# A change to a kernel

A Trainium2 kernel in Tile for eight cores. Each change is traced through the code before it is run; then its result is given, and at the end why.

## The inputs

From the reference program:

~~~python
kernel_name = 'mk_adj_resnorm_d2_adj_r2_e39ee8'
~~~

The reference program's inputs, by name, type and shape, before any split over the cores:

~~~text
x: bfloat16 [4096, 128]
adj: bfloat16 [4096, 4096]
L0_gnn_d_list: bfloat16 [3, 4096]
L0_gnn_weight: bfloat16 [128, 128]
L0_gnn_filt: bfloat16 [3, 4096]
L0_gnn_bias: bfloat16 [128]
L1_gnn_W_in: bfloat16 [128, 128]
L1_gnn_W_out: bfloat16 [128, 128]
~~~

## The kernel

This version passes the check below.

~~~python
import concourse.bass as bass
from concourse import mybir
F32 = mybir.dt.float32
BF = mybir.dt.bfloat16
ACTF = mybir.ActivationFunctionType
ALU = mybir.AluOpType
AX = mybir.AxisListType
GROUPS = [list(range(8))]
EPS = 1e-5
def input_shard_spec():
    return {}
def kernel(tc, ins, outs):
    nc = tc.nc
    x, adj = ins["x"], ins["adj"]
    w0, wi, wo = ins["L0_gnn_weight"], ins["L1_gnn_W_in"], ins["L1_gnn_W_out"]
    dl, fl, bias = ins["L0_gnn_d_list"], ins["L0_gnn_filt"], ins["L0_gnn_bias"]
    out = outs[0]
    adj_own = adj.rearrange("(q c b a e) j -> c q b a e j", q=4, c=8, b=2, a=32, e=2)
    x_own = x.rearrange("(q c b a e) f -> c q a b (e f)", q=4, c=8, b=2, a=32, e=2)
    x_all = x.rearrange("(q w a e) f -> q a w (e f)", q=4, w=16, a=32, e=2)
    dl_own = dl.rearrange("r (q c b a e) -> c q a r b e", q=4, c=8, b=2, a=32, e=2)
    fl_own = fl.rearrange("r (q c b a e) -> c q a r b e", q=4, c=8, b=2, a=32, e=2)
    out_v = out.rearrange("(q c b a e) f -> b q a c (e f)", q=4, c=8, b=2, a=32, e=2)
    with (
        tc.sbuf_pool(name="sb", bufs=1) as sb,
        tc.sbuf_pool(name="tmp", bufs=2) as tmp,
        tc.psum_pool(name="ps1", bufs=2) as ps1,
        tc.psum_pool(name="ps2", bufs=1) as ps2,
        tc.psum_pool(name="ps3", bufs=3) as ps3,
    ):
        L = [sb.tile([128, 4, 1024], BF, name=f"L{k}") for k in range(4)]
        AT = sb.tile([128, 16, 16, 32], F32, name="AT")
        AN = sb.tile([128, 4, 4096], BF, name="AN")
        X = sb.tile([128, 16, 258], BF, name="X")
        XO = sb.tile([128, 4, 128], BF, name="XO")
        Tm = sb.tile([128, 4, 128], BF, name="Tm")
        Tall = sb.tile([128, 8, 4, 128], BF, name="Tall")
        X1b = sb.tile([128, 4, 128], BF, name="X1b")
        X1f = sb.tile([128, 4, 128], F32, name="X1f")
        X1all = sb.tile([128, 8, 4, 128], BF, name="X1all")
        Qp = sb.tile([128, 8, 520], BF, name="Qp")
        Qall = sb.tile([128, 8, 520], BF, name="Qall")
        W0 = sb.tile([128, 128], BF, name="W0")
        WI = sb.tile([128, 128], BF, name="WI")
        WO = sb.tile([128, 128], BF, name="WO")
        BI = sb.tile([128, 128], BF, name="BI")
        D = sb.tile([128, 3, 4], BF, name="D")
        FL = sb.tile([128, 3, 4], BF, name="FL")
        S = sb.tile([128, 4], F32, name="S")
        XB = sb.tile([128, 4, 128], F32, name="XB")
        G = sb.tile([128, 512], BF, name="G")
        P3 = sb.tile([128, 512], BF, name="P3")
        rdeg = sb.tile([128, 4], F32, name="rdeg")
        cdeg = sb.tile([128, 4], F32, name="cdeg")
        degp = sb.tile([128, 32], F32, name="degp")
        Fm = sb.tile([128, 4, 128], BF, name="Fm")
        Fall = sb.tile([128, 8, 4, 128], BF, name="Fall")
        eps = sb.tile([128, 1], F32, name="eps")
        pid_s = nc.sync.partition_id()
        pid_a = nc.scalar.partition_id()
        pid_g = nc.gpsimd.partition_id()
        nc.vector.memset(eps[:], EPS)
        nc.vector.memset(X[:, :, 0:1], 1.0)
        nc.vector.memset(X[:, :, 257:258], 1.0)
        for q in range(4):
            nc.sync.dma_start(
                out=L[0][32 * q : 32 * q + 32, :, :],
                in_=adj_own[bass.ds(pid_s, 1), :, 0, :, 0, 1024 * q : 1024 * q + 1024].rearrange("o q a j -> a (o q) j"),
            )
        for q in range(4):
            nc.scalar.dma_start(out=X[32 * q : 32 * q + 32, :, 1:257], in_=x_all[q])
        for k in range(1, 4):
            eng, pid = (nc.sync, pid_s) if k != 2 else (nc.scalar, pid_a)
            for q in range(4):
                eng.dma_start(
                    out=L[k][32 * q : 32 * q + 32, :, :],
                    in_=adj_own[bass.ds(pid, 1), :, k // 2, :, k % 2, 1024 * q : 1024 * q + 1024].rearrange(
                        "o q a j -> a (o q) j"
                    ),
                )
        nc.gpsimd.dma_start(out=W0[:], in_=w0[:, :])
        nc.gpsimd.dma_start(out=WI[:], in_=wi[:, :])
        nc.gpsimd.dma_start(out=WO[:], in_=wo[:, :])
        nc.gpsimd.dma_start(out=BI[:], in_=bias[:].unsqueeze(0).to_broadcast([128, 128]))
        for q in range(4):
            s = slice(32 * q, 32 * q + 32)
            for r in range(3):
                nc.gpsimd.dma_start(out=D[s, r, :].rearrange("p (b e) -> p b e", b=2), in_=dl_own[bass.ds(pid_g, 1), q, :, r].rearrange("o a b e -> (o a) b e"))
                nc.gpsimd.dma_start(out=FL[s, r, :].rearrange("p (b e) -> p b e", b=2), in_=fl_own[bass.ds(pid_g, 1), q, :, r].rearrange("o a b e -> (o a) b e"))
            nc.gpsimd.dma_start(
                out=XO[s, :, :].rearrange("p (b e) f -> p b (e f)", b=2),
                in_=x_own[bass.ds(pid_g, 1), q].rearrange("o a b f -> (o a) b f"),
            )
        for q in range(4):
            eng, pid = (nc.sync, pid_s) if q % 2 == 0 else (nc.scalar, pid_a)
            for b in range(2):
                eng.dma_start(
                    out=AN[32 * q : 32 * q + 32, 2 * b : 2 * b + 2, :],
                    in_=adj_own[bass.ds(pid, 1), q, b].rearrange("o a e j -> (o a) e j"),
                )
        t3 = tmp.tile([128, 3, 4], F32, name="t3")
        nc.vector.tensor_tensor(out=t3[:], in0=D[:], in1=D[:], op=ALU.mult)
        nc.vector.tensor_tensor(out=t3[:], in0=t3[:], in1=FL[:], op=ALU.mult)
        nc.vector.tensor_reduce(out=S[:], in_=t3[:].rearrange("p r k -> p k r"), axis=AX.X, op=ALU.add)
        nc.vector.tensor_tensor(
            out=XB[:], in0=XO[:], in1=BI[:].unsqueeze(1).to_broadcast([128, 4, 128]), op=ALU.add
        )
        ATb = AT[:].rearrange("p w k c -> p w (k c)").bitcast(BF).rearrange("p w (i e) -> p w e i", e=2)
        def transpose_block(k):
            for q in range(4):
                nc.vector.transpose(
                    out=AT[:, :, 4 * k + q, :],
                    in_=L[k][:, q, :].bitcast(F32).rearrange("p (w a) -> p w a", a=32),
                )
        with tc.collective(
            replica_groups=GROUPS,
            shared_outs=[Tall[:], X1all[:], Qall[:], Fall[:]],
            sems=8,
        ) as cc:
            sems = cc.sems
            for k in range(4):
                transpose_block(k)
                acc = ps1.tile([128, 512], F32, name="acc")
                for w in range(16):
                    for e in range(2):
                        nc.tensor.matmul(
                            acc[:, e : e + 129],
                            lhsT=ATb[:, w, e, 128 * k : 128 * k + 128],
                            rhs=X[:, w, 129 * e : 129 * e + 129],
                            skip_group_check=True,
                            start=(w == 0 and e == 0),
                            stop=(w == 15 and e == 1),
                        )
                nc.scalar.activation(out=Tm[:, k, :], in_=acc[:, 1:129], func=ACTF.Copy, scale=S[:, k : k + 1])
                nc.vector.tensor_reduce(
                    out=rdeg[:, k : k + 1],
                    in_=acc[:, 0:258].rearrange("p (t s) -> p s t", s=129)[:, 0, :],
                    axis=AX.X,
                    op=ALU.add,
                )
                cc.remote_dma_broadcast_einops(
                    Tall[:, :, k, :], Tm[:, k, :], remote_sem=sems[k], repeat="R p f -> S p R f"
                )
                cc.wait_inc(sems[k], 16, acquire=[Tall[:, :, k, :]])
            nc.vector.tensor_reduce(
                out=degp[:].rearrange("p (w e) -> p w e", e=2), in_=ATb, axis=AX.X, op=ALU.add
            )
            nc.vector.tensor_copy(
                out=Qp[:].bitcast(F32)[:, :, 256:260], in_=degp[:].rearrange("p (s k) -> p s k", s=8)
            )
            ups = ps2.tile([128, 512], F32, name="ups")
            n = 0
            for k in range(4):
                for c in range(8):
                    nc.tensor.matmul(
                        ups[:],
                        lhsT=Tall[:, c, k, :],
                        rhs=ATb[:, 2 * c + k // 2, k % 2, :],
                        start=(n == 0),
                        stop=(n == 31),
                    )
                    n += 1
            nc.vector.tensor_copy(out=G[:], in_=ups[:])
            def layernorm(src, dst_b, dst_f):
                st = tmp.tile([128, 6], F32, name="st")
                mv = tmp.tile([128, 2], F32, name="mv")
                sd = tmp.tile([128, 1], F32, name="sd")
                rs = tmp.tile([128, 1], F32, name="rs")
                nc.vector.bn_stats(out=st[:], in_=src)
                nc.vector.bn_aggr(out=mv[:], in_=st[:])
                nc.scalar.activation(out=sd[:], in_=mv[:, 1:2], func=ACTF.Sqrt, bias=eps[:])
                nc.vector.reciprocal(out=rs[:], in_=sd[:])
                nc.vector.tensor_scalar(
                    out=dst_b, in0=src, scalar1=mv[:, 0:1], scalar2=rs[:], op0=ALU.subtract, op1=ALU.mult
                )
                if dst_f is not None:
                    nc.vector.tensor_scalar(
                        out=dst_f, in0=src, scalar1=mv[:, 0:1], scalar2=rs[:], op0=ALU.subtract, op1=ALU.mult
                    )
            zps = ps2.tile([128, 4, 128], F32, name="zps")
            for k in range(4):
                nc.tensor.matmul(
                    zps[:, k, :], lhsT=G[:, 128 * k : 128 * k + 128], rhs=W0[:], start=True, stop=True
                )
            for k in range(4):
                h = tmp.tile([128, 128], F32, name="h")
                nc.vector.tensor_tensor(out=h[:], in0=zps[:, k, :], in1=XB[:, k, :], op=ALU.add)
                layernorm(h[:], X1b[:, k, :], X1f[:, k, :])
            cc.remote_dma_broadcast_einops(X1all[:], X1b[:], remote_sem=sems[4], repeat="R p k f -> S p R k f")
            cc.wait_inc(sems[4], 16, acquire=[X1all[:]])
            for c in range(8):
                qps = ps3.tile([128, 512], F32, name="qps")
                for k in range(4):
                    nc.tensor.matmul(
                        qps[:],
                        lhsT=X1b[:, k, :],
                        rhs=AN[:, k, :].rearrange("p (q c r) -> p c q r", q=4, c=8)[:, c],
                        start=(k == 0),
                        stop=(k == 3),
                    )
                if c % 2 == 0:
                    nc.scalar.copy(out=Qp[:, c, 0:512].rearrange("p (b e q a) -> p b e q a", b=2, e=2, q=4), in_=qps[:].rearrange("p (q b a e) -> p b e q a", q=4, b=2, a=32))
                else:
                    nc.vector.tensor_copy(out=Qp[:, c, 0:512].rearrange("p (b e q a) -> p b e q a", b=2, e=2, q=4), in_=qps[:].rearrange("p (q b a e) -> p b e q a", q=4, b=2, a=32))
            cc.remote_dma_broadcast_einops(Qall[:], Qp[:], remote_sem=sems[5], rearrange="R p S f -> S p R f")
            cc.wait_inc(sems[5], 16, acquire=[Qall[:]])
            pps = ps2.tile([128, 512], F32, name="ups")
            n = 0
            for k in range(4):
                for c in range(8):
                    nc.tensor.matmul(
                        pps[:],
                        lhsT=X1all[:, c, k, :],
                        rhs=ATb[:, 2 * c + k // 2, k % 2, :],
                        start=(n == 0),
                        stop=(n == 31),
                    )
                    n += 1
            nc.scalar.copy(out=P3[:], in_=pps[:])
            nc.vector.tensor_reduce(
                out=cdeg[:], in_=Qall[:].bitcast(F32)[:, :, 256:260].rearrange("p s k -> p k s"), axis=AX.X, op=ALU.add
            )
            for dg in (rdeg, cdeg):
                z = tmp.tile([128, 4], F32, name="z")
                nc.vector.tensor_scalar(out=z[:], in0=dg[:], scalar1=0.0, scalar2=None, op0=ALU.is_le)
                g = tmp.tile([128, 4], F32, name="g")
                nc.vector.tensor_scalar(out=g[:], in0=dg[:], scalar1=0.0, scalar2=None, op0=ALU.is_gt)
                nc.vector.tensor_tensor(out=g[:], in0=g[:], in1=dg[:], op=ALU.mult)
                nc.vector.tensor_tensor(out=g[:], in0=g[:], in1=z[:], op=ALU.add)
                nc.vector.reciprocal(out=dg[:], in_=g[:])
            for k in range(4):
                b, e = k // 2, k % 2
                ops = ps3.tile([128, 2, 128], F32, name="qps")
                qp = ops[:, 0, :]
                for r in range(8):
                    lhs = Qall[:, r, 128 * k : 128 * k + 128]
                    nc.tensor.matmul(qp, lhsT=lhs, rhs=WO[:], start=(r == 0), stop=(r == 7))
                y = tmp.tile([128, 128], F32, name="y")
                nc.vector.scalar_tensor_tensor(
                    out=y[:], in0=qp, scalar=cdeg[:, k : k + 1], in1=X1f[:, k, :], op0=ALU.mult, op1=ALU.add
                )
                ips = ps1.tile([128, 512], F32, name="acc")
                nc.tensor.matmul(
                    ips[:, 0:128], lhsT=P3[:, 128 * k : 128 * k + 128], rhs=WI[:], start=True, stop=True
                )
                nc.vector.scalar_tensor_tensor(
                    out=y[:], in0=ips[:, 0:128], scalar=rdeg[:, k : k + 1], in1=y[:], op0=ALU.mult, op1=ALU.add
                )
                layernorm(y[:], Fm[:, k, :], None)
                if e == 1:
                    sl = slice(2 * b, 2 * b + 2)
                    cc.remote_dma_broadcast_einops(
                        Fall[:, :, sl, :], Fm[:, sl, :], remote_sem=sems[6 + b], repeat="R p k f -> S p R k f"
                    )
                    cc.wait_inc(sems[6 + b], 16, acquire=[Fall[:, :, sl, :]])
                    for q in range(4):
                        (nc.sync if q % 2 else nc.scalar).dma_start(
                            out=out_v[b, q],
                            in_=Fall[32 * q : 32 * q + 32, :, sl, :].rearrange("p c e f -> p c (e f)"),
                        )
~~~

## The check

Each version is built for the chip and then run in the instruction-level simulator with its race detector on. The run must end, and the outputs must be finite and agree with the reference within bounds. A version can fail by a data race, a semaphore race, a deadlock, NaN or inf, wrong values, a read of memory that it has not written, or a refusal by the build. The simulator fills memory that was never written with NaN and refuses most reads of bytes that still belong to an earlier tile. Tile gives a tile its slot at its first write; tiles of one tag take their slots in the order in which the code first writes them, while other ready work may be reordered; a deadlock over slots is found when the kernel is built. The race detector takes semaphore waits and drains, with what follows from them, as order. Queue order serves between TensorE's matmuls and transposes, except in the row-tile case below; on another engine it does not order a compute instruction's write after an earlier compute instruction's read, whatever the distance. It also counts as data races, when nothing orders them, two engines on one PSUM bank and 32-partition quadrant, reads included; two matmuls from different row tiles of one tiling mode into one bank and quadrant; and two Pool instructions in which different Q7 cores both read or both write the same 16 partitions, the cores being counted from each operand's start partition. A wait on an engine's compute instruction covers its earlier compute instructions. Most reads of SBUF or PSUM bytes last written under another tensor's name are refused, padding included.

## Change 1, to the kernel above

~~~diff
--- before.py
+++ after.py
@@ -1,10 +1,12 @@
 import concourse.bass as bass
 from concourse import mybir
+from concourse.masks import make_identity
 F32 = mybir.dt.float32
 BF = mybir.dt.bfloat16
 ACTF = mybir.ActivationFunctionType
 ALU = mybir.AluOpType
 AX = mybir.AxisListType
+ET = mybir.EngineType
 GROUPS = [list(range(8))]
 EPS = 1e-5
 def input_shard_spec():
@@ -18,109 +20,175 @@
     adj_own = adj.rearrange("(q c b a e) j -> c q b a e j", q=4, c=8, b=2, a=32, e=2)
     x_own = x.rearrange("(q c b a e) f -> c q a b (e f)", q=4, c=8, b=2, a=32, e=2)
     x_all = x.rearrange("(q w a e) f -> q a w (e f)", q=4, w=16, a=32, e=2)
-    dl_own = dl.rearrange("r (q c b a e) -> c q a r b e", q=4, c=8, b=2, a=32, e=2)
-    fl_own = fl.rearrange("r (q c b a e) -> c q a r b e", q=4, c=8, b=2, a=32, e=2)
-    out_v = out.rearrange("(q c b a e) f -> b q a c (e f)", q=4, c=8, b=2, a=32, e=2)
+    dl_own = dl.rearrange("r (q c s) -> c (r q) s", q=4, c=8)
+    fl_own = fl.rearrange("r (q c s) -> c (r q) s", q=4, c=8)
+    out_v = out.rearrange("(q c b a e) f -> b e q a c f", q=4, c=8, b=2, a=32, e=2)
     with (
         tc.sbuf_pool(name="sb", bufs=1) as sb,
-        tc.sbuf_pool(name="tmp", bufs=2) as tmp,
-        tc.psum_pool(name="ps1", bufs=2) as ps1,
-        tc.psum_pool(name="ps2", bufs=1) as ps2,
-        tc.psum_pool(name="ps3", bufs=3) as ps3,
+        tc.sbuf_pool(name="tmp", bufs=3) as tmp,
+        tc.psum_pool(name="ps", bufs=1) as ps,
     ):
+        def bank(n, shape=(128, 512), dt=F32):
+            return ps.tile(list(shape), dt, name=f"bank{n}", tag=f"bank{n}")
         L = [sb.tile([128, 4, 1024], BF, name=f"L{k}") for k in range(4)]
         AT = sb.tile([128, 16, 16, 32], F32, name="AT")
         AN = sb.tile([128, 4, 4096], BF, name="AN")
         X = sb.tile([128, 16, 258], BF, name="X")
         XO = sb.tile([128, 4, 128], BF, name="XO")
-        Tm = sb.tile([128, 4, 128], BF, name="Tm")
-        Tall = sb.tile([128, 8, 4, 128], BF, name="Tall")
-        X1b = sb.tile([128, 4, 128], BF, name="X1b")
+        Tm = [sb.tile([128, 128], BF, name=f"Tm{k}") for k in range(4)]
+        Tall = [sb.tile([128, 8, 128], BF, name=f"Tall{k}") for k in range(4)]
+        X1b = sb.tile([128, 4, 130], BF, name="X1b")
         X1f = sb.tile([128, 4, 128], F32, name="X1f")
-        X1all = sb.tile([128, 8, 4, 128], BF, name="X1all")
-        Qp = sb.tile([128, 8, 520], BF, name="Qp")
-        Qall = sb.tile([128, 8, 520], BF, name="Qall")
+        X1T = sb.tile([128, 4, 128], BF, name="X1T")
+        Ym = [sb.tile([128, 2, 128], BF, name=f"Ym{h}") for h in range(2)]
+        Yall = [sb.tile([128, 8, 2, 128], BF, name=f"Yall{h}") for h in range(2)]
+        Qp = [sb.tile([128, 8, 130], BF, name=f"Qp{q}") for q in range(4)]
+        Qall = [sb.tile([128, 8, 130], BF, name=f"Qall{q}") for q in range(4)]
+        QT = sb.tile([128, 4, 4, 32], BF, name="QT")
+        Y1 = sb.tile([128, 4, 128], F32, name="Y1")
         W0 = sb.tile([128, 128], BF, name="W0")
         WI = sb.tile([128, 128], BF, name="WI")
         WO = sb.tile([128, 128], BF, name="WO")
-        BI = sb.tile([128, 128], BF, name="BI")
-        D = sb.tile([128, 3, 4], BF, name="D")
-        FL = sb.tile([128, 3, 4], BF, name="FL")
+        BI = sb.tile([1, 128], BF, name="BI")
+        ones1 = sb.tile([1, 128], BF, name="ones1")
+        ones12 = sb.tile([12, 1], F32, name="ones12")
+        ident = sb.tile([128, 128], BF, name="ident")
+        D = sb.tile([12, 128], BF, name="D")
+        FL = sb.tile([12, 128], BF, name="FL")
+        V = sb.tile([12, 128], F32, name="V")
+        V2 = sb.tile([12, 2, 2, 4, 32], F32, name="V2")
+        M4 = sb.tile([12, 4], F32, name="M4")
         S = sb.tile([128, 4], F32, name="S")
-        XB = sb.tile([128, 4, 128], F32, name="XB")
-        G = sb.tile([128, 512], BF, name="G")
-        P3 = sb.tile([128, 512], BF, name="P3")
+        G = [sb.tile([128, 256], BF, name=f"G{h}") for h in range(2)]
         rdeg = sb.tile([128, 4], F32, name="rdeg")
-        cdeg = sb.tile([128, 4], F32, name="cdeg")
-        degp = sb.tile([128, 32], F32, name="degp")
-        Fm = sb.tile([128, 4, 128], BF, name="Fm")
-        Fall = sb.tile([128, 8, 4, 128], BF, name="Fall")
+        Fm = [sb.tile([128, 128], BF, name=f"Fm{k}") for k in range(4)]
+        Fall = [sb.tile([128, 8, 128], BF, name=f"Fall{k}") for k in range(4)]
         eps = sb.tile([128, 1], F32, name="eps")
-        pid_s = nc.sync.partition_id()
-        pid_a = nc.scalar.partition_id()
-        pid_g = nc.gpsimd.partition_id()
-        nc.vector.memset(eps[:], EPS)
-        nc.vector.memset(X[:, :, 0:1], 1.0)
-        nc.vector.memset(X[:, :, 257:258], 1.0)
-        for q in range(4):
-            nc.sync.dma_start(
-                out=L[0][32 * q : 32 * q + 32, :, :],
-                in_=adj_own[bass.ds(pid_s, 1), :, 0, :, 0, 1024 * q : 1024 * q + 1024].rearrange("o q a j -> a (o q) j"),
+        dmy = sb.tile([128, 1], F32, name="dmy")
+        ATb = AT[:].rearrange("p w k c -> p w (k c)").bitcast(BF).rearrange("p w (i e) -> p w e i", e=2)
+        def recip_deg(dst, deg, n):
+            z = tmp.tile([128, n], F32, name="z")
+            g = tmp.tile([128, n], F32, name="g")
+            nc.vector.tensor_scalar(out=z[:], in0=deg, scalar1=0.0, scalar2=None, op0=ALU.is_le)
+            nc.vector.scalar_tensor_tensor(out=g[:], in0=deg, scalar=0.0, in1=z[:], op0=ALU.max, op1=ALU.add)
+            nc.vector.reciprocal(out=dst, in_=g[:])
+        def normalize_stats(srcs):
+            n = len(srcs)
+            st = tmp.tile([128, n, 6], F32, name="st")
+            mv = tmp.tile([128, n, 2], F32, name="mv")
+            sd = tmp.tile([128, n], F32, name="sd")
+            rs = tmp.tile([128, n], F32, name="rs")
+            for m, src in enumerate(srcs):
+                nc.vector.bn_stats(out=st[:, m, :], in_=src)
+            for m in range(n):
+                nc.vector.bn_aggr(out=mv[:, m, :], in_=st[:, m, :])
+            nc.scalar.activation(out=sd[:], in_=mv[:, :, 1], func=ACTF.Sqrt, bias=eps[:])
+            nc.vector.reciprocal(out=rs[:], in_=sd[:])
+            return mv, rs
+        with (
+            tc.manual_schedule(engines={ET.PE, ET.DVE, ET.Activation, ET.SP, ET.Pool}),
+            tc.collective(
+                replica_groups=GROUPS,
+                shared_outs=[t[:] for t in (*Tall, *Yall, *Qall, *Fall)],
+                sems=14,
+            ) as cc,
+        ):
+            sems = cc.sems
+            n_sent = [0]
+            def send(dst, src, **pattern):
+                sem = sems[n_sent[0]]
+                n_sent[0] += 1
+                inc = cc.remote_dma_broadcast_einops(dst[:], src, remote_sem=sem, **pattern)
+                cc.wait_inc(sem, inc, acquire=[dst[:]])
+            for q in range(4):
+                nc.scalar.dma_start(out=X[32 * q : 32 * q + 32, :, 1:257], in_=x_all[q])
+            pid_s = nc.sync.partition_id()
+            for k in range(4):
+                parts = 2 if k == 3 else 1
+                n = 1024 // parts
+                for j0 in range(0, 1024, n):
+                    for q in range(4):
+                        nc.sync.dma_start(
+                            out=L[k][32 * q : 32 * q + 32, :, j0 : j0 + n],
+                            in_=adj_own[
+                                bass.ds(pid_s, 1), :, k // 2, :, k % 2, 1024 * q + j0 : 1024 * q + j0 + n
+                            ].rearrange("o q a j -> a (o q) j"),
+                        )
+            pid_g = nc.gpsimd.partition_id()
+            nc.gpsimd.dma_start(out=D[:], in_=dl_own[bass.ds(pid_g, 1)].rearrange("o r s -> (o r) s"))
+            nc.gpsimd.dma_start(out=FL[:], in_=fl_own[bass.ds(pid_g, 1)].rearrange("o r s -> (o r) s"))
+            make_identity(nc, ident[:])
+            for q in range(4):
+                nc.gpsimd.dma_start(
+                    out=XO[32 * q : 32 * q + 32, :, :].rearrange("p (b e) f -> p b (e f)", b=2),
+                    in_=x_own[bass.ds(pid_g, 1), q].rearrange("o a b f -> (o a) b f"),
+                )
+            nc.gpsimd.dma_start(out=W0[:], in_=w0[:, :])
+            nc.gpsimd.dma_start(out=BI[:], in_=bias[:].unsqueeze(0))
+            nc.gpsimd.dma_start(out=WI[:], in_=wi[:, :])
+            nc.gpsimd.dma_start(out=WO[:], in_=wo[:, :])
+            for h in range(2):
+                for b in range(2):
+                    for q in range(4):
+                        nc.sync.dma_start(
+                            out=AN[32 * q : 32 * q + 32, 2 * b : 2 * b + 2, 2048 * h : 2048 * h + 2048],
+                            in_=adj_own[bass.ds(pid_s, 1), q, b, :, :, 2048 * h : 2048 * h + 2048].rearrange(
+                                "o a e j -> (o a) e j"
+                            ),
+                        )
+            nc.vector.memset(X[:, :, 0:1], 1.0)
+            nc.vector.memset(X[:, :, 257:258], 1.0)
+            nc.vector.memset(eps[:], EPS)
+            nc.vector.memset(ones1[:], 1.0)
+            nc.vector.memset(ones12[:], 1.0)
+            nc.vector.memset(X1b[:, :, 128:130], 1.0)
+            nc.scalar.activation(out=dmy[:], in_=eps[:], func=ACTF.Sqrt, bias=eps[:])
+            nc.vector.tensor_tensor(out=V[:], in0=D[:], in1=D[:], op=ALU.mult)
+            nc.vector.tensor_tensor(out=V[:], in0=V[:], in1=FL[:], op=ALU.mult)
+            nc.vector.tensor_reduce(
+                out=M4[:], in_=ident[0:12, 0:12].rearrange("p (r q) -> p q r", r=3), axis=AX.X, op=ALU.add
             )
-        for q in range(4):
-            nc.scalar.dma_start(out=X[32 * q : 32 * q + 32, :, 1:257], in_=x_all[q])
-        for k in range(1, 4):
-            eng, pid = (nc.sync, pid_s) if k != 2 else (nc.scalar, pid_a)
             for q in range(4):
-                eng.dma_start(
-                    out=L[k][32 * q : 32 * q + 32, :, :],
-                    in_=adj_own[bass.ds(pid, 1), :, k // 2, :, k % 2, 1024 * q : 1024 * q + 1024].rearrange(
-                        "o q a j -> a (o q) j"
-                    ),
-                )
-        nc.gpsimd.dma_start(out=W0[:], in_=w0[:, :])
-        nc.gpsimd.dma_start(out=WI[:], in_=wi[:, :])
-        nc.gpsimd.dma_start(out=WO[:], in_=wo[:, :])
-        nc.gpsimd.dma_start(out=BI[:], in_=bias[:].unsqueeze(0).to_broadcast([128, 128]))
-        for q in range(4):
-            s = slice(32 * q, 32 * q + 32)
-            for r in range(3):
-                nc.gpsimd.dma_start(out=D[s, r, :].rearrange("p (b e) -> p b e", b=2), in_=dl_own[bass.ds(pid_g, 1), q, :, r].rearrange("o a b e -> (o a) b e"))
-                nc.gpsimd.dma_start(out=FL[s, r, :].rearrange("p (b e) -> p b e", b=2), in_=fl_own[bass.ds(pid_g, 1), q, :, r].rearrange("o a b e -> (o a) b e"))
-            nc.gpsimd.dma_start(
-                out=XO[s, :, :].rearrange("p (b e) f -> p b (e f)", b=2),
-                in_=x_own[bass.ds(pid_g, 1), q].rearrange("o a b f -> (o a) b f"),
-            )
-        for q in range(4):
-            eng, pid = (nc.sync, pid_s) if q % 2 == 0 else (nc.scalar, pid_a)
-            for b in range(2):
-                eng.dma_start(
-                    out=AN[32 * q : 32 * q + 32, 2 * b : 2 * b + 2, :],
-                    in_=adj_own[bass.ds(pid, 1), q, b].rearrange("o a e j -> (o a) e j"),
-                )
-        t3 = tmp.tile([128, 3, 4], F32, name="t3")
-        nc.vector.tensor_tensor(out=t3[:], in0=D[:], in1=D[:], op=ALU.mult)
-        nc.vector.tensor_tensor(out=t3[:], in0=t3[:], in1=FL[:], op=ALU.mult)
-        nc.vector.tensor_reduce(out=S[:], in_=t3[:].rearrange("p r k -> p k r"), axis=AX.X, op=ALU.add)
-        nc.vector.tensor_tensor(
-            out=XB[:], in0=XO[:], in1=BI[:].unsqueeze(1).to_broadcast([128, 4, 128]), op=ALU.add
-        )
-        ATb = AT[:].rearrange("p w k c -> p w (k c)").bitcast(BF).rearrange("p w (i e) -> p w e i", e=2)
-        def transpose_block(k):
-            for q in range(4):
-                nc.vector.transpose(
-                    out=AT[:, :, 4 * k + q, :],
-                    in_=L[k][:, q, :].bitcast(F32).rearrange("p (w a) -> p w a", a=32),
-                )
-        with tc.collective(
-            replica_groups=GROUPS,
-            shared_outs=[Tall[:], X1all[:], Qall[:], Fall[:]],
-            sems=8,
-        ) as cc:
-            sems = cc.sems
-            for k in range(4):
-                transpose_block(k)
-                acc = ps1.tile([128, 512], F32, name="acc")
+                nc.vector.tensor_scalar(
+                    out=V2[:, :, :, q, :],
+                    in0=V[:].rearrange("p (b a e) -> p b e a", b=2, e=2),
+                    scalar1=M4[:, q : q + 1],
+                    scalar2=None,
+                    op0=ALU.mult,
+                )
+            sps = bank(3, (128, 4))
+            for k in range(4):
+                nc.tensor.matmul(
+                    sps[:, k : k + 1],
+                    lhsT=V2[:, k // 2, k % 2].rearrange("p q a -> p (q a)"),
+                    rhs=ones12[:],
+                    start=True,
+                    stop=True,
+                )
+            nc.vector.tensor_copy(out=S[:], in_=sps[:])
+            ups = [bank(2, (128, 256)), bank(4, (128, 256))]
+            n_mm = [0, 0]
+            def pass2(k, lo, hi):
+                h = lo // 256
+                for c in range(8):
+                    nc.tensor.matmul(
+                        ups[h][:, lo - 256 * h : hi - 256 * h],
+                        lhsT=Tall[k][:, c, :],
+                        rhs=ATb[:, 2 * c + k // 2, k % 2, lo:hi],
+                        start=(n_mm[h] == 0),
+                        stop=(k == 3 and c == 7),
+                        skip_group_check=True,
+                    )
+                    n_mm[h] += 1
+            for k in range(4):
+                for wq in range(4):
+                    nc.vector.transpose(
+                        out=AT[:, 4 * wq : 4 * wq + 4, 4 * k : 4 * k + 4, :].rearrange("p w k c -> p k w c"),
+                        in_=L[k][:, :, 256 * wq : 256 * wq + 256]
+                        .bitcast(F32)
+                        .rearrange("p q (w a) -> p q w a", a=32),
+                    )
+                acc = bank(k % 2)
                 for w in range(16):
                     for e in range(2):
                         nc.tensor.matmul(
@@ -131,130 +199,191 @@
                             start=(w == 0 and e == 0),
                             stop=(w == 15 and e == 1),
                         )
-                nc.scalar.activation(out=Tm[:, k, :], in_=acc[:, 1:129], func=ACTF.Copy, scale=S[:, k : k + 1])
+                nc.scalar.activation(out=Tm[k][:], in_=acc[:, 1:129], func=ACTF.Copy, scale=S[:, k : k + 1])
+                send(Tall[k], Tm[k][:], repeat="R p f -> S p R f")
+                dg = tmp.tile([128, 1], F32, name="dg")
                 nc.vector.tensor_reduce(
-                    out=rdeg[:, k : k + 1],
+                    out=dg[:],
                     in_=acc[:, 0:258].rearrange("p (t s) -> p s t", s=129)[:, 0, :],
                     axis=AX.X,
                     op=ALU.add,
                 )
-                cc.remote_dma_broadcast_einops(
-                    Tall[:, :, k, :], Tm[:, k, :], remote_sem=sems[k], repeat="R p f -> S p R f"
-                )
-                cc.wait_inc(sems[k], 16, acquire=[Tall[:, :, k, :]])
-            nc.vector.tensor_reduce(
-                out=degp[:].rearrange("p (w e) -> p w e", e=2), in_=ATb, axis=AX.X, op=ALU.add
-            )
-            nc.vector.tensor_copy(
-                out=Qp[:].bitcast(F32)[:, :, 256:260], in_=degp[:].rearrange("p (s k) -> p s k", s=8)
-            )
-            ups = ps2.tile([128, 512], F32, name="ups")
-            n = 0
-            for k in range(4):
-                for c in range(8):
-                    nc.tensor.matmul(
-                        ups[:],
-                        lhsT=Tall[:, c, k, :],
-                        rhs=ATb[:, 2 * c + k // 2, k % 2, :],
-                        start=(n == 0),
-                        stop=(n == 31),
-                    )
-                    n += 1
-            nc.vector.tensor_copy(out=G[:], in_=ups[:])
-            def layernorm(src, dst_b, dst_f):
-                st = tmp.tile([128, 6], F32, name="st")
-                mv = tmp.tile([128, 2], F32, name="mv")
-                sd = tmp.tile([128, 1], F32, name="sd")
-                rs = tmp.tile([128, 1], F32, name="rs")
-                nc.vector.bn_stats(out=st[:], in_=src)
-                nc.vector.bn_aggr(out=mv[:], in_=st[:])
-                nc.scalar.activation(out=sd[:], in_=mv[:, 1:2], func=ACTF.Sqrt, bias=eps[:])
-                nc.vector.reciprocal(out=rs[:], in_=sd[:])
-                nc.vector.tensor_scalar(
-                    out=dst_b, in0=src, scalar1=mv[:, 0:1], scalar2=rs[:], op0=ALU.subtract, op1=ALU.mult
-                )
-                if dst_f is not None:
+                recip_deg(rdeg[:, k : k + 1], dg[:], 1)
+                if k == 1:
+                    pass2(0, 0, 256)
+                elif k == 2:
+                    pass2(1, 0, 256)
+                    pass2(0, 256, 384)
+                    pass2(1, 256, 384)
+                elif k == 3:
+                    pass2(0, 384, 512)
+                    pass2(1, 384, 512)
+                    pass2(2, 0, 256)
+                    pass2(2, 256, 512)
+            zps = [bank(3, (128, 2, 128)), bank(5, (128, 2, 128))]
+            for h in range(2):
+                nc.tensor.matmul(
+                    zps[h][:].rearrange("p k f -> p (k f)"),
+                    lhsT=ident[:],
+                    rhs=XO[:, 2 * h : 2 * h + 2, :].rearrange("p k f -> p (k f)"),
+                    start=True,
+                    stop=False,
+                    skip_group_check=True,
+                )
+                for m in range(2):
+                    nc.tensor.matmul(
+                        zps[h][:, m, :], lhsT=ones1[:], rhs=BI[:], start=False, stop=False, skip_group_check=True
+                    )
+            for h in range(2):
+                pass2(3, 256 * h, 256 * h + 256)
+            for h in range(2):
+                nc.scalar.copy(out=G[h][:], in_=ups[h][:])
+                for m in range(2):
+                    nc.tensor.matmul(
+                        zps[h][:, m, :],
+                        lhsT=G[h][:, 128 * m : 128 * m + 128],
+                        rhs=W0[:],
+                        start=False,
+                        stop=True,
+                        skip_group_check=True,
+                    )
+            def p3out_bank(n):
+                return bank(n, (128, 3, 129))
+            def p3out(tile, q, c0, k, start):
+                for c in range(c0, min(c0 + 3, 8)):
+                    nc.tensor.matmul(
+                        tile[:, c - c0, :],
+                        lhsT=AN[:, k, 1024 * q + 128 * c : 1024 * q + 128 * c + 128],
+                        rhs=X1b[:, k, 0:129],
+                        start=start and c == c0,
+                        stop=(k == 3),
+                        skip_group_check=True,
+                    )
+            def p3out_evac(tile, q, c0, eng):
+                n = min(3, 8 - c0)
+                if eng is nc.scalar:
+                    nc.scalar.copy(out=Qp[q][:, c0 : c0 + n, 0:129], in_=tile[:, 0:n, :])
+                else:
+                    nc.vector.tensor_copy(out=Qp[q][:, c0 : c0 + n, 0:129], in_=tile[:, 0:n, :])
+            h0 = {}
+            tps = {}
+            for h in range(2):
+                mv, rs = normalize_stats([zps[h][:, m, :] for m in range(2)])
+                nmr = tmp.tile([128, 2], F32, name="nmr")
+                for m in range(2):
                     nc.vector.tensor_scalar(
-                        out=dst_f, in0=src, scalar1=mv[:, 0:1], scalar2=rs[:], op0=ALU.subtract, op1=ALU.mult
-                    )
-            zps = ps2.tile([128, 4, 128], F32, name="zps")
-            for k in range(4):
-                nc.tensor.matmul(
-                    zps[:, k, :], lhsT=G[:, 128 * k : 128 * k + 128], rhs=W0[:], start=True, stop=True
-                )
-            for k in range(4):
-                h = tmp.tile([128, 128], F32, name="h")
-                nc.vector.tensor_tensor(out=h[:], in0=zps[:, k, :], in1=XB[:, k, :], op=ALU.add)
-                layernorm(h[:], X1b[:, k, :], X1f[:, k, :])
-            cc.remote_dma_broadcast_einops(X1all[:], X1b[:], remote_sem=sems[4], repeat="R p k f -> S p R k f")
-            cc.wait_inc(sems[4], 16, acquire=[X1all[:]])
-            for c in range(8):
-                qps = ps3.tile([128, 512], F32, name="qps")
-                for k in range(4):
-                    nc.tensor.matmul(
-                        qps[:],
-                        lhsT=X1b[:, k, :],
-                        rhs=AN[:, k, :].rearrange("p (q c r) -> p c q r", q=4, c=8)[:, c],
-                        start=(k == 0),
-                        stop=(k == 3),
-                    )
-                if c % 2 == 0:
-                    nc.scalar.copy(out=Qp[:, c, 0:512].rearrange("p (b e q a) -> p b e q a", b=2, e=2, q=4), in_=qps[:].rearrange("p (q b a e) -> p b e q a", q=4, b=2, a=32))
-                else:
-                    nc.vector.tensor_copy(out=Qp[:, c, 0:512].rearrange("p (b e q a) -> p b e q a", b=2, e=2, q=4), in_=qps[:].rearrange("p (q b a e) -> p b e q a", q=4, b=2, a=32))
-            cc.remote_dma_broadcast_einops(Qall[:], Qp[:], remote_sem=sems[5], rearrange="R p S f -> S p R f")
-            cc.wait_inc(sems[5], 16, acquire=[Qall[:]])
-            pps = ps2.tile([128, 512], F32, name="ups")
-            n = 0
-            for k in range(4):
-                for c in range(8):
-                    nc.tensor.matmul(
-                        pps[:],
-                        lhsT=X1all[:, c, k, :],
-                        rhs=ATb[:, 2 * c + k // 2, k % 2, :],
-                        start=(n == 0),
-                        stop=(n == 31),
-                    )
-                    n += 1
-            nc.scalar.copy(out=P3[:], in_=pps[:])
-            nc.vector.tensor_reduce(
-                out=cdeg[:], in_=Qall[:].bitcast(F32)[:, :, 256:260].rearrange("p s k -> p k s"), axis=AX.X, op=ALU.add
-            )
-            for dg in (rdeg, cdeg):
-                z = tmp.tile([128, 4], F32, name="z")
-                nc.vector.tensor_scalar(out=z[:], in0=dg[:], scalar1=0.0, scalar2=None, op0=ALU.is_le)
-                g = tmp.tile([128, 4], F32, name="g")
-                nc.vector.tensor_scalar(out=g[:], in0=dg[:], scalar1=0.0, scalar2=None, op0=ALU.is_gt)
-                nc.vector.tensor_tensor(out=g[:], in0=g[:], in1=dg[:], op=ALU.mult)
-                nc.vector.tensor_tensor(out=g[:], in0=g[:], in1=z[:], op=ALU.add)
-                nc.vector.reciprocal(out=dg[:], in_=g[:])
-            for k in range(4):
-                b, e = k // 2, k % 2
-                ops = ps3.tile([128, 2, 128], F32, name="qps")
-                qp = ops[:, 0, :]
-                for r in range(8):
-                    lhs = Qall[:, r, 128 * k : 128 * k + 128]
-                    nc.tensor.matmul(qp, lhsT=lhs, rhs=WO[:], start=(r == 0), stop=(r == 7))
+                        out=X1b[:, 2 * h + m, 0:128],
+                        in0=zps[h][:, m, :],
+                        scalar1=mv[:, m, 0:1],
+                        scalar2=rs[:, m : m + 1],
+                        op0=ALU.subtract,
+                        op1=ALU.mult,
+                    )
+                nc.vector.scalar_tensor_tensor(
+                    out=nmr[:], in0=mv[:, :, 0], scalar=-1.0, in1=rs[:], op0=ALU.mult, op1=ALU.mult
+                )
+                for m in range(2):
+                    nc.scalar.activation(
+                        out=X1f[:, 2 * h + m, :],
+                        in_=zps[h][:, m, :],
+                        func=ACTF.Identity,
+                        scale=rs[:, m : m + 1],
+                        bias=nmr[:, m : m + 1],
+                    )
+                if h == 0:
+                    for i, (q, c0) in enumerate((q, c0) for q in range(2) for c0 in (0, 3, 6)):
+                        h0[q, c0] = p3out_bank((6, 7, 0, 1, 2, 4)[i])
+                for k in (2 * h, 2 * h + 1):
+                    for (q, c0), t in h0.items():
+                        p3out(t, q, c0, k, start=(k == 0))
+                tp = bank(3 + 2 * h, (128, 2, 128), BF)
+                for m in range(2):
+                    nc.tensor.transpose(tp[:, m, :], X1b[:, 2 * h + m, 0:128], ident[:])
+                nc.scalar.copy(out=X1T[:, 2 * h : 2 * h + 2, :], in_=tp[:])
+                yp = bank(3 + 2 * h, (128, 2, 128))
+                for m in range(2):
+                    nc.tensor.matmul(yp[:, m, :], lhsT=X1T[:, 2 * h + m, :], rhs=WI[:], start=True, stop=True)
+                nc.scalar.copy(out=Ym[h][:], in_=yp[:])
+                send(Yall[h], Ym[h][:], repeat="R p k f -> S p R k f")
+            for q in range(2):
+                for c0 in (0, 3, 6):
+                    p3out_evac(h0[q, c0], q, c0, nc.vector if c0 == 3 else nc.scalar)
+                send(Qall[q], Qp[q][:], rearrange="R p S f -> S p R f")
+            for q in range(2, 4):
+                for i, c0 in enumerate((0, 3, 6)):
+                    t = p3out_bank((6, 7, 0, 1, 2, 4)[3 * (q - 2) + i])
+                    for k in range(4):
+                        p3out(t, q, c0, k, start=(k == 0))
+                    p3out_evac(t, q, c0, nc.vector if c0 == 3 else nc.scalar)
+                send(Qall[q], Qp[q][:], rearrange="R p S f -> S p R f")
+            accs = {}
+            def p3in(k):
+                accs[k] = bank((3, 5, 6, 7)[k], (128, 128))
+                n = 0
+                for k2 in range(4):
+                    for c in range(8):
+                        nc.tensor.matmul(
+                            accs[k][:],
+                            lhsT=ATb[:, 2 * c + k2 // 2, k2 % 2, 128 * k : 128 * k + 128],
+                            rhs=Yall[k2 // 2][:, c, k2 % 2, :],
+                            start=(n == 0),
+                            stop=(n == 31),
+                        )
+                        n += 1
+            def qsum(q):
+                qs = tmp.tile([128, 129], F32, name="qs")
+                qn = tmp.tile([128, 128], BF, name="qn")
+                rc = tmp.tile([128, 1], F32, name="rc")
+                nc.vector.tensor_reduce(
+                    out=qs[:], in_=Qall[q][:, :, 0:129].rearrange("p r f -> p f r"), axis=AX.X, op=ALU.add
+                )
+                recip_deg(rc[:], qs[:, 128:129], 1)
+                nc.vector.tensor_scalar(out=qn[:], in0=qs[:, 0:128], scalar1=rc[:], scalar2=None, op0=ALU.mult)
+                return qn
+            def qtrans(q, qn):
+                tq = bank((0, 1, 2, 4)[q], (128, 128), BF)
+                nc.tensor.transpose(tq[:], qn[:], ident[:])
+                nc.scalar.copy(
+                    out=QT[:, :, q, :].rearrange("f (b e) a -> f b e a", b=2),
+                    in_=tq[:].rearrange("f (b a e) -> f b e a", b=2, e=2),
+                )
+            p3in(0)
+            p3in(1)
+            qn = [qsum(q) for q in range(2)]
+            for q in range(2):
+                qtrans(q, qn[q])
+            p3in(2)
+            qn += [qsum(q) for q in range(2, 4)]
+            for q in range(2, 4):
+                qtrans(q, qn[q])
+            for h in range(2):
+                op = bank(0 + h, (128, 2, 128))
+                for m in range(2):
+                    k = 2 * h + m
+                    nc.tensor.matmul(
+                        op[:, m, :], lhsT=QT[:, k].rearrange("f q a -> f (q a)"), rhs=WO[:], start=True, stop=True
+                    )
+                nc.vector.tensor_tensor(
+                    out=Y1[:, 2 * h : 2 * h + 2, :], in0=op[:], in1=X1f[:, 2 * h : 2 * h + 2, :], op=ALU.add
+                )
+            p3in(3)
+            for k in range(4):
                 y = tmp.tile([128, 128], F32, name="y")
                 nc.vector.scalar_tensor_tensor(
-                    out=y[:], in0=qp, scalar=cdeg[:, k : k + 1], in1=X1f[:, k, :], op0=ALU.mult, op1=ALU.add
-                )
-                ips = ps1.tile([128, 512], F32, name="acc")
-                nc.tensor.matmul(
-                    ips[:, 0:128], lhsT=P3[:, 128 * k : 128 * k + 128], rhs=WI[:], start=True, stop=True
-                )
-                nc.vector.scalar_tensor_tensor(
-                    out=y[:], in0=ips[:, 0:128], scalar=rdeg[:, k : k + 1], in1=y[:], op0=ALU.mult, op1=ALU.add
-                )
-                layernorm(y[:], Fm[:, k, :], None)
-                if e == 1:
-                    sl = slice(2 * b, 2 * b + 2)
-                    cc.remote_dma_broadcast_einops(
-                        Fall[:, :, sl, :], Fm[:, sl, :], remote_sem=sems[6 + b], repeat="R p k f -> S p R k f"
-                    )
-                    cc.wait_inc(sems[6 + b], 16, acquire=[Fall[:, :, sl, :]])
-                    for q in range(4):
-                        (nc.sync if q % 2 else nc.scalar).dma_start(
-                            out=out_v[b, q],
-                            in_=Fall[32 * q : 32 * q + 32, :, sl, :].rearrange("p c e f -> p c (e f)"),
-                        )
+                    out=y[:], in0=accs[k][:], scalar=rdeg[:, k : k + 1], in1=Y1[:, k, :], op0=ALU.mult, op1=ALU.add
+                )
+                mv, rs = normalize_stats([y[:]])
+                nc.vector.tensor_scalar(
+                    out=Fm[k][:],
+                    in0=y[:],
+                    scalar1=mv[:, 0, 0:1],
+                    scalar2=rs[:],
+                    op0=ALU.subtract,
+                    op1=ALU.mult,
+                )
+                send(Fall[k], Fm[k][:], repeat="R p f -> S p R f")
+            for k in range(4):
+                for q in range(4):
+                    (nc.sync if q % 2 else nc.scalar).dma_start(
+                        out=out_v[k // 2, k % 2, q], in_=Fall[k][32 * q : 32 * q + 32, :, :]
+                    )
~~~

### Trace

1. Hunks in order. Hunk 1: imports `make_identity`, adds `ET`. Hunk 2: new views `dl_own`, `fl_own`, `out_v`; one PSUM pool with tags `bank0`..`bank7`, bufs=1; `tmp` bufs=3; per-block `Tm`, `Tall`, `Ym`, `Yall`, `Qp[q]`, `Qall[q]` [128, 8, 130], `Fm`, `Fall`; `X1b` widened to 130 columns; `S` through `V2`, `M4`, `ones12`; manual schedule; `send` over 14 semaphores; new load order; `pass2` split by column range. Hunk 3: per-k `send`, `recip_deg`, the `pass2` calls. Hunk 4: `zps` accumulates X, bias and G·W0; `p3out`, `p3in`, `qsum`, `qtrans`; Y is sent in place of X1; four final sends and 16 stores.

2. Semaphores. `send` runs for Tall 4 times, Yall 2, Qall 4 and Fall 4. The total is 14, indices 0..13, against `sems=14`. Each semaphore carries one transfer and one wait, so no two transfers share a count. The increment is now the call's return value where the passing code had 16; the lines that define it are not printed.

3. The S path. `dl_own` merges r (stride 4·8·128 = 4096) with q (stride 1024, count 4), so partition 4r+q is one even stride of 1024. M4[p, q] sums ident[p, 4r+q] over r, which is 1 where p%4 == q. V2 then holds V only in slot q = p%4. The K=12 matmul with ones sums r and returns S at partition 32q+a. All operands are fp32 and `ones12` is memset. The values agree with the old S.

4. Does `transpose` still cover AT? For wq=0 the input is L[k][:, :, 0:256], which is 128 fp32 columns or w=0..3, and the output is w 0..3, slots 4k..4k+3. For wq=3 it is columns 768..1024 and w 12..15. The order k w c matches q w a. Coverage is full.

5. `pass2` flags. ups[0]: at k=1 the call `pass2(0, 0, 256)` starts with n_mm=0 and writes the whole tile. ups[1]: at k=2 `pass2(0, 256, 384)` starts and clears the bits of the entire bank, while writing tile columns 0:128. At k=3 `pass2(0, 384, 512)` meets clear bits in columns 128:256, so it overwrites and sets them; the PSUM page of the Trainium skill gives exactly that behaviour. Source 0 has ranges 0-256, 256-384, 384-512, as has source 1; sources 2 and 3 are full. Each range is used only after its AT block is transposed. Closed by `start=(n_mm[h] == 0)`.

6. Could the bank slots deadlock under the fixed order? Bank 3: sps is read by the copy to S, then zps[0], tp, yp, accs[0]. X1f's reads of zps[0] precede tp, `X1T` copies tp before yp, and `Ym` copies yp before accs[0]. Bank 5 is the same for h=1. Banks 0 and 1: acc for k=0..3, each followed by its two reads, then h0, then q=2 (6) and q=3 (1), tq, op. Banks 2 and 4: ups, copied to G before h0[1,3] and h0[1,6] write. Banks 6 and 7: h0, q=2 tiles, accs[2], accs[3]. In every succession the last access is printed earlier than the new first write, so no cycle shows.

7. `tmp` with 3 slots: `qn` for q=3 reuses the slot of q=0, whose only reader, `qtrans(0, ...)`, is printed earlier. `y` for k=3 reuses k=0's slot after its own layernorm. No cycle.

8. zps arithmetic. The ident matmul with start writes 256 columns, the K=1 bias matmuls add, and G·W0 adds. ident and ones1 are BF, as are XO and BI. The K=1 products all sit on row tile 0, and the others span the full array, so no two distinct row tiles of one mode meet here. DVE and ACT both read zps, and Tile orders same-bank accesses of one tensor by two engines. X1f = z·rs − mean·rs equals the old expression.

9. `p3out`, first trip: tile (0,0) in bank 6, k=0, c=0 with start, c=1 and c=2 without. They take columns 0:129, 129:258, 258:387 of one 512-column bank with bits cleared once, then k=1..3 add. The last trip, c0=6, fills two of three thirds. `rhs=X1b[:, k, 0:129]` has column 128 = 1.0 from `memset(X1b[:, :, 128:130], 1.0)`, so output column 128 is the column degree.

10. Which bytes of `Qp[q]` are then written? The evacuation is `out=Qp[q][:, c0 : c0 + n, 0:129]` with n = 3, 3, 2, for c = 0..7. The tile is [128, 8, 130]. Column 129 of each of the 8 rows is left out. Is there a memset that fills it? The DVE memsets listed are X twice, eps, ones1, ones12 and X1b; Pool writes only ident and loads. None names Qp. So 8 elements on every partition of Qp[0] remain unwritten.

11. Who reads column 129? `send(Qall[q], Qp[q][:], rearrange="R p S f -> S p R f")` takes the full tile, f = 130. The transfer therefore reads 8 never-written elements per partition, for q=0 first and then for q=1..3. In the passing kernel Qp had 520 columns, with 0:512 from the PSUM copies and 512:520 from `degp` through the fp32 view, so the whole-tile send was covered there. Removing that layout removed the cover. Downstream, `Qall[q][:, :, 0:129]` leaves column 129 out of the sum, so the NaN would not reach an output; the offence is the read itself.

12. Remaining places. `p3in` uses 2c + k2//2 and k2%2 for lhsT and `Yall[k2 // 2][:, c, k2 % 2, :]` for rhs, matching the old pairing. `tp` and `tq` are BF transposes of BF inputs with unit step and even runs, which is legal for PSUM. QT reorders (b a e) to (b e) with q, a inside, agreeing with Fm's partition order. Dividing by the column degree before WO is linear and equal. `out_v[k // 2, k % 2, q]` is [32, 8, 128], as is the Fall slice. Each tile of Tall, Yall, Ym and Fm is written in full before it is read, and each block of X1T before it is read.

13. Weighing. Banks, flags, index maps and semaphore counts hold. One fault stands on every schedule: the send of `Qp[q][:]` reads column 129, which no line writes. It depends on the simulator checking a transfer's source, which the stated check (a read of memory not written fails) supports. NaN carried along the way is the nearest alternative label. The forecast is a refused read of unwritten memory at the first Qp send.

Verdict before the run: it reads memory that it has not written, or goes out of bounds (chance of passing: 17 in 100).

### Result

The version read memory that it had not written, or went out of bounds.

~~~text
concourse.bass_interp.WorkerFailure: Worker process crashed during simulation: 1 (exit code 1), 2 (exit code 1), 3 (exit code 1), 4 (exit code 1), 5 (exit code 1), 6 (exit code 1), 7 (exit code 1), 8 (exit code 1)
Worker 1 raised RuntimeError: Attempt to read data for sbuf tensor Qp0_126 (id: 29) accessed memory that's partially uninitialized
(The other workers' errors are in this exception's `raised`, and on stderr.)
~~~

## Trying a fix

Steps 10 and 11 found this fault. The message's `Qp0_126` is `Qp[0]`, and its partly uninitialized bytes match column 129 of the eight rows, read by `send(Qall[q], Qp[q][:], ...)`. All four `Qp` tiles need that column filled before their sends.

~~~diff
--- before.py
+++ after.py
@@ -143,4 +143,6 @@
             nc.vector.memset(ones12[:], 1.0)
             nc.vector.memset(X1b[:, :, 128:130], 1.0)
+            for q in range(4):
+                nc.vector.memset(Qp[q][:, :, 129:130], 0.0)
             nc.scalar.activation(out=dmy[:], in_=eps[:], func=ACTF.Sqrt, bias=eps[:])
             nc.vector.tensor_tensor(out=V[:], in0=D[:], in1=D[:], op=ALU.mult)
~~~

The evacuations write columns 0:129 of all eight rows and the memsets write column 129, so each `Qp[q]` is whole when sent, and Tile makes the send wait for both. The memsets use no new slot or semaphore, stand early in the VectorE order and have no wait of their own. The remaining risk is a fault that the crash hid: the later sends, the reused banks, or slots under the manual schedule. Chance of passing: 83 in 100.

The patched version passed the check.

The pass confirms that column 129 of the four `Qp` tiles was the missing write, and shows that no fault hidden behind the crash fails the check; it was not run on a chip. The patch cures the fault that the check names: the bytes that the sends read are now written. By the code it changes no output, since no line uses the padding. It keeps the whole change, gives up no overlap that the code shows, and adds four small VectorE writes. Another place is the send itself, over columns 0:129 on both sides; no run tested that.

## Why change 1 failed

The deciding rule comes from the check: most reads of memory that the version has not written fail, this send's among them, whether or not the value is used later. A send that takes a whole tile counts as a read of its padding. Before the change, the copy from `degp` filled the columns of `Qp` that the PSUM copies left out.

On a chip the unwritten column would travel as leftover bytes into column 129 of `Qall[q]`. The only reader there, `Qall[q][:, :, 0:129]` in `qsum`, leaves it out, so by the code no output depends on it. Only the checker objects (not run on a chip).

The trace in hindsight. The forecast was right, and by the true cause. Steps 10 and 11 decided it, and they hold: one compared the columns written with the tile's width, the other followed the full-tile send.

Two labels are off and change nothing in the verdict. Step 1 speaks of a hunk 4, but the diff has three hunks, and the third holds what step 1 divides between hunks 3 and 4. Step 6 writes "q=3 (1)", but the q=3 tile in bank 1 is the one with c0 = 0.

The result settles step 13's doubt whether the simulator checks a transfer's source. Step 2 left open the increment that the call returns; in a push each of the eight senders adds 2 to a receiver's semaphore, 16 in all, and the patched version passed with those lines. It also passed with the banks and flags of steps 5 to 7 as they stood.

To carry over. When a tile is padded beyond what its producers write (130 columns, 129 written) and a send takes the whole tile, check that some line writes the padding first, even if no later arithmetic reads it.
